# Time-mixing recurrence, ternary feed-forward, context attention and top-three mixture of experts

A Trainium2 kernel in raw Bass, and a series of changes to it. Each change is traced through the code, then its result is given.

Each compute engine runs `passage` over 25 slots per group of two batch rows. A passage works on three groups at once: experts for group `g`, the layer stage for `g + 1` and the recurrence for `g + 2`. Two opening passages fill this pipeline and two closing ones drain it, with a register loop `Fori` between them. TensorE multiplies expert and router operands in three passes over high and low float32r halves. ScalarE makes high halves and activations, while Pool and VectorE make low halves, statistics, scans and the router. Counting semaphores order all buffers and banks, and most thresholds in a passage are a multiple of the group index plus an offset.

## The inputs

The reference program's inputs, by name, type and shape:

~~~text
x: float32 [16, 128, 256]
ctx_2048: float32 [16, 128, 256]
mask_BxSx4224_bf0: bool [16, 128, 528]
g_xattn: float32 [2]
g_ffn: float32 [2]
L0_xattn_w: float32 [256]
L0_xattn_u: float32 [256]
L0_ffn_up_weight: float32 [1024, 256]
L0_ffn_down_weight: float32 [256, 1024]
L0_ffn_up_scale: float32 [1024]
L0_ffn_down_scale: float32 [256]
L0_ffn_output_scale: float32 [1]
L1_xattn_wq: float32 [256, 256]
L1_xattn_wk: float32 [256, 256]
L1_xattn_wv: float32 [256, 256]
L1_xattn_wo: float32 [256, 256]
L1_ffn_W1: float32 [7, 256, 256]
L1_ffn_Wg: float32 [7, 256, 256]
L1_ffn_W2: float32 [7, 256, 256]
L1_ffn_Ws1: float32 [256, 256]
L1_ffn_Wsg: float32 [256, 256]
L1_ffn_Ws2: float32 [256, 256]
L1_ffn_gate_w: float32 [256, 7]
L1_ffn_gate_b: float32 [7]
L1_ffn_biases: float32 [7]
~~~

## The kernel

This version passes the check below. Parts that the changes do not touch are left out, as marked.

~~~python
import concourse.bass as bass
from concourse import mybir
from contextlib import ExitStack
from types import SimpleNamespace
F32 = mybir.dt.float32
F32R = mybir.dt.float32r
ALU = mybir.AluOpType
ACT = mybir.ActivationFunctionType
AX_X = mybir.AxisListType.X
P = 128
EPS = 1e-5
NEVER = -1e30
TOP_K = 3
SLOTS = 25
RING = 3
ROUTER_STEPS = 16
KTR, YTR = 3, 13
LTR1, UP, DN = 1, (2, 3, 4, 5), (4, 5, 6, 7)
LTR2, QKV_Q, QKV_K, QKV_V = 9, 11, 11, 12
SCORE, PTR, PV, OTR, WO, LTR3 = 14, 16, 18, 19, 21, 23
GATE = 1
def flamingo_kernel(nc, x, ctx_in, ctxT_in, g_xattn, g_ffn, w_in, w_cols, u_cols, upT_in, downT_in, up_cols,
                    down_scale, output_scale, wqT_in, wkT_in, wvT_in, woT_in, W1, Wg, W2, Ws1, Wsg,
                    Ws2, gate_w, gate_b, biases, out):
    B, T, D = x.shape
    C = D // P
    H = upT_in.shape[1]
    M = H // P
    NE = W1.shape[0] + 1
    NR = W1.shape[0]
    G = 2
    NG = B // G
    N = G * T
    PAIRS = M // 2
    assert T == P and C == 2 and NE == 8 and N * 2 == 512
    ctx = ExitStack()
    with ctx:
        def sb(name, shape, dt=F32):
            return ctx.enter_context(nc.sbuf_tensor(name, shape, dt))
        def bank(name):
            return ctx.enter_context(nc.psum_tensor(name, [P, 512], F32))
# ... lines 42 to 50 left out
        att_lo = sb("att_lo", [P, 4, C, D], F32R)
        gate_raw = sb("gate_raw", [P, C, NE])
        gate_hi = sb("gate_hi", [P, C, NE], F32R)
        gate_lo = sb("gate_lo", [P, C, NE], F32R)
        ident = sb("ident", [P, P])
        wu = sb("wu", [P, 2, C])
        chan = sb("chan", [P, 6, C])
        decay = sb("decay", [P, C, G, T])
        ramp = sb("ramp", [P, D])
        time_col = sb("time_col", [P, 1])
        gates_raw = sb("gates_raw", [P, 5])
        gates = sb("gates", [P, 4])
        half_gate = sb("half_gate", [P, 1])
        down_row = sb("down_row", [P, D])
        up_col = sb("up_col", [P, M])
        router_bias = sb("router_bias", [P, 2, NE])
        earlier = sb("earlier", [P, NE, NE])
        minus_half = sb("minus_half", [P, G])
        eps = sb("eps", [P, G])
        xw = sb("xw", [P, G, D])
        vT = sb("vT", [P, C, G, T])
        ea = sb("ea", [P, C, G, T])
        eb = sb("eb", [P, C, G, T])
        p_state = sb("p_state", [P, 1 + C * N])
        q_state = sb("q_state", [P, 1 + C * N])
        p_late, q_late = p_state[:, 0:C * N], q_state[:, 0:C * N]
        xwn = p_late.rearrange("p (b d) -> p b d", b=G)
        stat_w = sb("stat_w", [P, G, 6])
        mv_w = sb("mv_w", [P, G, 2])
        rstd_w = sb("rstd_w", [P, 2, G])
        x1 = sb("x1", [P, G, D])
        stat_1 = sb("stat_1", [P, G, 6])
        mv_1 = sb("mv_1", [P, G, 2])
        rstd_1 = sb("rstd_1", [P, 2, G])
        x23 = sb("x23", [P, G, D])
        xfn = sb("xfn", [P, G, D])
        att = xfn
# ... lines 88 to 123 left out
        SIGNS = len(pieces)
# ... lines 125 to 128 left out
        LAYER_PIECES = len(pieces)
# ... lines 130 to 149 left out
        s = SimpleNamespace(**{n: ctx.enter_context(nc.semaphore(n)) for n in names})
        def wait(eng, sem, value):
            if not (isinstance(value, int) and value <= 0):
                eng.wait_ge(sem, value)
# ... lines 154 to 157 left out
        def group(g):
            return bass.ds(g * G, G)
        def f32(ap):
            return ap.bitcast(F32)
        def flat(ap):
            return ap.rearrange("p a b -> p (a b)")
        def flat3(ap):
            return ap.rearrange("p a b c -> p (a b c)")
        landed = (s.ld_piece0, s.ld_piece1, s.ld_piece2)
        def piece_of(layer, slot):
            if layer:
                return LAYER_PIECES + slot
            return slot - 1 if 1 <= slot <= LAYER_PIECES else len(pieces)
        block = ctx.enter_context(nc.Block())
        @block.sync
        def _(sp):
            def load_wkv(g):
                for c in range(C):
                    sp.dma_start(vT[:, c], ctxT_g[:, c, group(g), :]).then_inc(s.ld_v, 16)
                sp.dma_start(xw[:], x_g[:, group(g), :]).then_inc(s.ld_x, 16)
            def load_ctx(g):
                for c in range(C):
                    sp.dma_start(ctxT_a[:, c], ctxT_g[:, c, group(g), :]).then_inc(s.ld_ctxT, 16)
                sp.dma_start(ctx_a[:], ctx_g[:, group(g), :]).then_inc(s.ld_ctx, 16)
            def next_ctx(f):
                sp.wait_ge(s.kc_lo, f + 1)
                sp.wait_ge(s.vc_lo, f + 1)
                load_ctx(f + 1)
            def next_wkv(g):
                sp.wait_ge(s.x1_ready, g + 1)
                load_wkv(g + 1)
            def store(g):
                sp.wait_ge(s.acc_done, NE * g + NE)
                sp.dma_start(out_g[:, group(g), :], acc[:]).then_inc(s.stored, 16)
            def load_piece(n):
                if n >= RING:
                    if n - RING < SIGNS:
                        sp.wait_ge(s.sign_done, n - RING + 1)
                    else:
                        sp.wait_ge(s.split_lo_done, n - RING - SIGNS + 1)
                sp.dma_start(work[:, n % RING].rearrange("p (c n) -> p c n", c=2), pieces[n]).then_inc(landed[n % RING], 16)
# ... lines 199 to 231 left out
            for g in range(NG - 3, NG):
                store(g)
            sp.wait_ge(s.stored, 16 * NG)
        @block.tensor
        def _(pe):
            def transpose8(dst, src):
                for c in range(C):
                    for b in range(G):
                        last = nc.tensor.transpose(dst[:, (c * G + b) * P:(c * G + b + 1) * P],
                                                   src[:, b, c * P:(c + 1) * P], ident[:])
                return last
            def three_pass(dst, pairs):
                steps = [ops for (ah, al), (bh, bl) in pairs for ops in ((ah, bh), (al, bh), (ah, bl))]
                for i, (a, b) in enumerate(steps):
                    last = nc.tensor.matmul(dst, a, b, start=(i == 0), stop=(i == len(steps) - 1))
                return last
            def weights_by_tokens(dst, hi, lo, col0, mh, ml):
                for n in range(2):
                    cols = slice(col0 + n * P, col0 + (n + 1) * P)
                    last = three_pass(dst[:, n * N:(n + 1) * N],
                                      [((hi[:, d, cols], lo[:, d, cols]), (mh[:, d], ml[:, d])) for d in range(C)])
                return last
            def tokens_by_weights(dst, mh, ml, hi, lo):
                for b in range(G):
                    tok = slice(b * P, (b + 1) * P)
                    last = three_pass(dst[:, b * D:(b + 1) * D],
                                      [((mh[:, d, tok], ml[:, d, tok]), (hi[:, d], lo[:, d])) for d in range(C)])
                return last
            def expert_slot(g, slot):
                e, part = divmod(slot, 3)
                if slot < 3 * NE and part == 0:
                    if e == 0:
                        pe.wait_ge(s.xmh_ready, g + 1)
                        pe.wait_ge(s.xml_ready, g + 1)
                    wait(pe, s.act_done, NE * g + max(e - 1, 0))
                    weights_by_tokens(bank_h1[e % 2], moe_hi[:, e, 0], moe_lo[:, e, 0], 0, xmh, xml).then_inc(s.h1_done, 1)
                elif slot < 3 * NE and part == 1:
                    wait(pe, s.gated_ready, NE * g + max(e - 1, 0))
                    weights_by_tokens(bank_h2[e % 2], moe_hi[:, e, 1], moe_lo[:, e, 1], 0, xmh, xml).then_inc(s.h2_done, 1)
                    if slot == GATE:
                        wait(pe, s.acc_done, NE * g)
                        for b in range(G):
                            tok = slice(b * P, (b + 1) * P)
                            last = three_pass(bank_out[:, b * NE:(b + 1) * NE],
                                              [((xmh[:, d, tok], xml[:, d, tok]), (gate_hi[:, d], gate_lo[:, d]))
                                               for d in range(C)])
                        last.then_inc(s.logits_done, 1)
                else:
                    d = e - 1
                    if d < 0:
                        return
                    pe.wait_ge(s.glo_ready, NE * g + d + 1)
                    if d == 0:
                        pe.wait_ge(s.r_step, ROUTER_STEPS * g + 1)
                    else:
                        pe.wait_ge(s.acc_done, NE * g + d)
                    tokens_by_weights(bank_out, gated_hi[:, d % 2], gated_lo[:, d % 2],
                                      moe_hi[:, d, 2], moe_lo[:, d, 2]).then_inc(s.out_done, 1)
            def wkv_slot(g, slot):
                if slot == KTR:
                    pe.wait_ge(s.w_ramped, g + 1)
                    wait(pe, s.xh_ready, 2 * g - 1)
                    wait(pe, s.xl_ready, 2 * g - 1)
                    transpose8(side[0], xwn).then_inc(s.ktr_done, 1)
                if slot == YTR:
                    pe.wait_ge(s.y_ready, g + 1)
                    wait(pe, s.kh_ready, g)
                    wait(pe, s.kl_ready, g)
                    for b in range(G):
                        for c in range(C):
# ... lines 302 to 304 left out
            def layer_slot(f, slot, beside_wkv):
                if slot == LTR1:
                    pe.wait_ge(s.xn_ready, 3 * f + 1)
                    wait(pe, s.xmh_ready, f)
                    wait(pe, s.xml_ready, f)
                    transpose8(side[0], xfn).then_inc(s.ltr1_done, 1)
                for p in range(PAIRS):
# ... lines 312 to 380 left out
                if slot == LTR3:
                    pe.wait_ge(s.xn_ready, 3 * f + 3)
                    transpose8(side[0], xfn).then_inc(s.ltr3_done, 1)
            def passage(g, experts, layer, wkv):
                for slot in range(SLOTS):
                    if experts:
                        expert_slot(g, slot)
                    if wkv:
                        wkv_slot(g + 2, slot)
                    if layer:
                        layer_slot(g + 1, slot, wkv)
            pe.wait_ge(s.ident_ready, 2)
            passage(-2, False, False, True)
            pe.wait_ge(s.sign_done, SIGNS)
            pe.wait_ge(s.split_lo_done, LAYER_PIECES - SIGNS)
            passage(-1, False, True, True)
            pe.wait_ge(s.gate_lo_ready, 1)
            pe.wait_ge(s.split_lo_done, len(splits))
            passage(0, True, True, True)
            with pe.Fori(1, NG - 2) as g:
                passage(g, True, True, True)
            passage(NG - 2, True, True, False)
            passage(NG - 1, True, False, False)
        @block.scalar
        def _(act):
            def expert_slot(g, slot):
                e, part = divmod(slot, 3)
                if slot >= 3 * NE:
                    return
                if part == 0:
                    act.wait_ge(s.h1_done, NE * g + e + 1)
                    wait(act, s.glo_ready, NE * g + max(e - 1, 0))
                    nc.scalar.activation(act_buf[:, e % 2], bank_h1[e % 2][:], ACT.Tanh, scale=0.5).then_inc(s.tanh_done, 1)
                if part == 1:
                    act.wait_ge(s.gated_ready, NE * g + e + 1)
                    wait(act, s.out_done, NE * g + max(e - 1, 0))
                    nc.scalar.activation(flat(gated_hi[:, e % 2]), act_buf[:, e % 2], ACT.Copy).then_inc(s.ghi_ready, 1)
                if slot == 3:
                    act.wait_ge(s.r_centred, g + 1)
                    nc.scalar.activation(prb[:, 1], prb[:, 0], ACT.Exp).then_inc(s.r_exp, 1)
            def wkv_slot(g, slot):
                if slot == KTR:
                    act.wait_ge(s.ktr_done, g + 1)
                    if isinstance(g, int) and g == 0:
                        act.wait_ge(s.chan_step, 7)
                    for dst, row in ((ea, 3), (eb, 4)):
                        for c in range(C):
                            last = nc.scalar.activation(flat(dst[:, c]), side[0][:, c * N:(c + 1) * N], ACT.Exp,
                                                        bias=chan[:, row, c:c + 1])
                    last.then_inc(s.exp_done, 1)
            def split_hi(dst, src, done, scale=1.0):
                nc.scalar.activation(dst, src, ACT.Copy, scale=scale).then_inc(done, 1)
            def layer_slot(f, slot):
# ... lines 434 to 436 left out
                if slot == UP[0]:
                    act.wait_ge(s.ld_ctxT, 16 * C * (f + 1))
                    wait(act, s.score_done, f)
                    split_hi(flat3(kh[:, 0]), flat3(ctxT_a[:]), s.kc_hi)
                    act.wait_ge(s.ld_ctx, 16 * (f + 1))
                    wait(act, s.pv_done, f)
                    split_hi(flat(vh[:, 0]), flat(ctx_a[:]), s.vc_hi)
                for p in range(PAIRS):
                    if slot == UP[p]:
                        act.wait_ge(s.up_done, PAIRS * f + p + 1)
                        wait(act, s.hid_lo_ready, PAIRS * f + p)
                        for k in range(2):
                            last = nc.scalar.activation(hid[:, k * N:(k + 1) * N], side[2][:, k * N:(k + 1) * N],
                                                        ACT.Relu, scale=up_col[:, 2 * p + k:2 * p + k + 1])
                        last.then_inc(s.hid_ready, 1)
                        act.wait_ge(s.hid_ready, PAIRS * f + p + 1)
                        wait(act, s.dn_done, PAIRS * f + p - 1)
                        split_hi(flat(hid_hi[:, p % 2]), hid[:], s.hid_hi_ready)
                if slot == LTR2:
# ... lines 456 to 489 left out
            def split_piece(n):
                act.wait_ge(landed[n % RING], 16 * (n // RING + 1))
                split_hi(splits[n - SIGNS][0], work[:, n % RING].rearrange("p (c n) -> p c n", c=2), s.split_hi_done)
            def passage(g, experts, layer, wkv):
                for slot in range(SLOTS):
                    if experts:
                        expert_slot(g, slot)
                    if wkv:
                        wkv_slot(g + 2, slot)
                    if layer:
                        layer_slot(g + 1, slot)
                    if not experts and SIGNS <= piece_of(layer, slot) < len(pieces):
                        split_piece(piece_of(layer, slot))
            act.wait_ge(s.chan_step, 1)
            nc.scalar.activation(chan[:, 5], chan[:, 5], ACT.Exp).then_inc(s.chan_step, 1)
            act.wait_ge(s.ld_gates, 48)
            nc.scalar.activation(gates[:], gates_raw[:, 0:4], ACT.Tanh).then_inc(s.gates_ready, 1)
            passage(-2, False, False, True)
            act.wait_ge(s.ld_upcol, 16)
            act.wait_ge(s.ld_gatew, 16)
            split_hi(flat(gate_hi[:]), flat(gate_raw[:]), s.gate_hi_ready)
            passage(-1, False, True, True)
            passage(0, True, True, True)
            with act.Fori(1, NG - 2) as g:
                passage(g, True, True, True)
            passage(NG - 2, True, True, False)
            passage(NG - 1, True, False, False)
        @block.gpsimd
        def _(pool):
            def rstd(mv, rv, step, ready_in, count, ready):
                pool.wait_ge(ready_in, count)
                nc.gpsimd.tensor_tensor(rv[:, 0], mv[:, :, 1], eps[:], ALU.add).then_inc(step, 1)
                pool.wait_ge(step, count)
                nc.gpsimd.tensor_tensor(rv[:, 1], rv[:, 0], minus_half[:], ALU.pow).then_inc(ready, 1)
            def expert_slot(g, slot):
                e, part = divmod(slot, 3)
                if slot < 3 * NE and part == 1:
                    pool.wait_ge(s.ghi_ready, NE * g + e + 1)
                    nc.gpsimd.tensor_tensor(flat(gated_lo[:, e % 2]), act_buf[:, e % 2], flat(f32(gated_hi[:, e % 2])),
                                            ALU.subtract).then_inc(s.glo_ready, 1)
            def wkv_slot(g, slot):
                if slot == 0:
                    rstd(mv_w, rstd_w, s.w_rv, s.w_mv, g + 1, s.w_rstd)
                if slot == 1:
                    pool.wait_ge(s.w_norm, g + 1)
                    for b in range(G):
                        last = nc.gpsimd.tensor_tensor(xwn[:, b], xwn[:, b], ramp[:], ALU.add)
                    last.then_inc(s.w_ramped, 1)
                if slot == KTR + 2:
                    pool.wait_ge(s.den_ready, g + 1)
                    nc.gpsimd.tensor_tensor(flat3(eb[:]), flat3(eb[:]), flat3(vT[:]), ALU.mult).then_inc(s.ebv_ready, 1)
                    pool.wait_ge(s.ebv_ready, g + 1)
                    pool.wait_ge(s.p_scanned, g + 1)
                    nc.gpsimd.tensor_tensor(p_late, p_late, flat3(eb[:]), ALU.add).then_inc(s.num_ready, 1)
                if slot == YTR:
                    rstd(mv_1, rstd_1, s.rv1_step, s.mv1_step, g + 1, s.rstd1_ready)
            def layer_slot(f, slot):
# ... lines 547 to 550 left out
                for p in range(PAIRS):
                    if slot == UP[p]:
                        pool.wait_ge(s.hid_hi_ready, PAIRS * f + p + 1)
                        nc.gpsimd.tensor_tensor(flat(hid_lo[:, p % 2]), hid[:], flat(f32(hid_hi[:, p % 2])),
                                                ALU.subtract).then_inc(s.hid_lo_ready, 1)
                if slot == UP[-1]:
                    pool.wait_ge(s.kc_hi, f + 1)
                    nc.gpsimd.tensor_tensor(flat3(kl[:, 0]), flat3(ctxT_a[:]), flat3(f32(kh[:, 0])),
                                            ALU.subtract).then_inc(s.kc_lo, 1)
                    pool.wait_ge(s.vc_hi, f + 1)
                    nc.gpsimd.tensor_tensor(flat(vl[:, 0]), flat(ctx_a[:]), flat(f32(vh[:, 0])),
                                            ALU.subtract).then_inc(s.vc_lo, 1)
            def split_piece(n):
                hi, lo = splits[n - SIGNS]
                pool.wait_ge(s.split_hi_done, n - SIGNS + 1)
                nc.gpsimd.tensor_tensor(lo, work[:, n % RING].rearrange("p (c n) -> p c n", c=2), f32(hi),
                                        ALU.subtract).then_inc(s.split_lo_done, 1)
            def passage(g, experts, layer, wkv):
                for slot in range(SLOTS):
                    if experts:
                        expert_slot(g, slot)
                    if wkv:
                        wkv_slot(g + 2, slot)
                    if layer:
                        layer_slot(g + 1, slot)
                    if not experts and SIGNS <= piece_of(layer, slot) < len(pieces):
                        split_piece(piece_of(layer, slot))
            nc.gpsimd.memset(minus_half[:], -0.5).then_inc(s.consts_pool, 1)
            nc.gpsimd.memset(eps[:], EPS).then_inc(s.consts_pool, 1)
            nc.gpsimd.iota(time_col[:], pattern=[[0, 1]], base=0, channel_multiplier=-1,
                           allow_small_or_imprecise_dtypes=True).then_inc(s.consts_pool, 1)
            nc.gpsimd.memset(ident[:], 0.0).then_inc(s.ident_ready, 1)
            pool.wait_ge(s.ident_ready, 1)
            nc.gpsimd.affine_select(out=ident[:], in_=ident[:], compare_op=ALU.not_equal, fill=1.0, base=0,
                                    pattern=[[-1, P]], channel_multiplier=1).then_inc(s.ident_ready, 1)
            nc.gpsimd.memset(router_bias[:], NEVER).then_inc(s.bias_fill, 1)
            nc.gpsimd.memset(gate_raw[:], 0.0).then_inc(s.bias_fill, 1)
            nc.gpsimd.memset(earlier[:], 0.0).then_inc(s.consts_pool, 1)
            pool.wait_ge(s.consts_pool, 4)
            for e in range(1, NE):
                last = nc.gpsimd.memset(earlier[:, e, 0:e], 1.0)
            last.then_inc(s.consts_pool, 1)
            pool.wait_ge(s.ramp_ready, 1)
            passage(-2, False, False, True)
            pool.wait_ge(s.gate_hi_ready, 1)
            nc.gpsimd.tensor_tensor(flat(gate_lo[:]), flat(gate_raw[:]), flat(f32(gate_hi[:])),
                                    ALU.subtract).then_inc(s.gate_lo_ready, 1)
            passage(-1, False, True, True)
            passage(0, True, True, True)
            with pool.Fori(1, NG - 2) as g:
                passage(g, True, True, True)
            passage(NG - 2, True, True, False)
            passage(NG - 1, True, False, False)
        @block.vector
        def _(dve):
            def stats(src, stat, mv, stat_done, mv_done, count):
                for b in range(G):
                    last = nc.vector.bn_stats(stat[:, b], src[:, b])
                last.then_inc(stat_done, 1)
                dve.wait_ge(s.ident_ready, 2)
                dve.wait_ge(stat_done, count)
                for b in range(G):
                    last = nc.vector.bn_aggr(mv[:, b], stat[:, b])
                last.then_inc(mv_done, 1)
            def normalise(dst, src, mv, rv, done):
                for b in range(G):
                    last = nc.vector.tensor_scalar(dst[:, b], src[:, b], mv[:, b, 0:1], rv[:, 1, b:b + 1],
                                                   ALU.subtract, ALU.mult)
                last.then_inc(done, 1)
            def split_lo(dst, src, hi, done):
                nc.vector.tensor_tensor(dst, src, hi, ALU.subtract).then_inc(done, 1)
            def router(g, slot):
                base = ROUTER_STEPS * g
                def step(k, ins):
                    ins.then_inc(s.r_step, 1)
                    dve.wait_ge(s.r_step, base + k)
                logits, expo, probs, biased, rank, chosen = (prb[:, i] for i in range(6))
                def by_expert(col):
                    return col.unsqueeze(2).to_broadcast([P, G, NE])
                def bias(i):
                    return router_bias[:, i].unsqueeze(1).to_broadcast([P, G, NE])
                if slot == GATE:
                    dve.wait_ge(s.logits_done, g + 1)
                    step(1, nc.vector.tensor_tensor(logits, bank_out[:, 0:G * NE].rearrange("p (b e) -> p b e", b=G),
                                                    bias(0), ALU.add))
                    step(2, nc.vector.reduce_max(red[:, 0], logits, AX_X))
                    nc.vector.tensor_tensor(logits, logits, by_expert(red[:, 0]), ALU.subtract).then_inc(s.r_centred, 1)
                if slot == GATE + 3:
                    dve.wait_ge(s.r_exp, g + 1)
                    step(3, nc.vector.reduce_sum(red[:, 1], expo, AX_X))
                    step(4, nc.vector.reciprocal(red[:, 2], red[:, 1]))
                    step(5, nc.vector.tensor_tensor(probs, expo, by_expert(red[:, 2]), ALU.mult))
                    step(6, nc.vector.tensor_tensor(biased, probs, bias(1), ALU.add))
                    other = biased.unsqueeze(2).to_broadcast([P, G, NE, NE])
                    own = biased.unsqueeze(3).to_broadcast([P, G, NE, NE])
                    step(7, nc.vector.tensor_tensor(cmp_gt[:], other, own, ALU.is_gt))
                    step(8, nc.vector.tensor_tensor(cmp_eq[:], other, own, ALU.is_equal))
                    step(9, nc.vector.tensor_tensor(cmp_eq[:], cmp_eq[:], earlier[:].unsqueeze(1).to_broadcast([P, G, NE, NE]),
                                                    ALU.mult))
                    step(10, nc.vector.tensor_tensor(cmp_gt[:], cmp_gt[:], cmp_eq[:], ALU.add))
                    step(11, nc.vector.reduce_sum(rank, cmp_gt[:], AX_X))
                    step(12, nc.vector.scalar_tensor_tensor(chosen, rank, float(TOP_K), probs, ALU.is_lt, ALU.mult))
                    step(13, nc.vector.reduce_sum(red[:, 3], chosen, AX_X))
                    step(14, nc.vector.reciprocal(red[:, 4], red[:, 3]))
                    step(15, nc.vector.tensor_scalar(red[:, 4], red[:, 4], half_gate[:], None, ALU.mult))
                    step(16, nc.vector.tensor_tensor(wgt[:], chosen, by_expert(red[:, 4]), ALU.mult))
                    nc.vector.tensor_copy(wgt[:, :, NE - 1], half_gate[:].to_broadcast([P, G])).then_inc(s.wgt_ready, 1)
            def expert_slot(g, slot):
                e, part = divmod(slot, 3)
                if slot < 3 * NE and part == 0:
                    dve.wait_ge(s.tanh_done, NE * g + e + 1)
                    nc.vector.scalar_tensor_tensor(act_buf[:, e % 2], act_buf[:, e % 2], 1.0, bank_h1[e % 2][:],
                                                   ALU.add, ALU.mult).then_inc(s.act_done, 1)
                if slot < 3 * NE and part == 1:
                    dve.wait_ge(s.h2_done, NE * g + e + 1)
                    dve.wait_ge(s.act_done, NE * g + e + 1)
                    nc.vector.tensor_tensor(act_buf[:, e % 2], act_buf[:, e % 2], bank_h2[e % 2][:],
                                            ALU.mult).then_inc(s.gated_ready, 1)
                d = e - 1
                if (part == 2 or slot == 3 * NE) and d >= 0:
                    dve.wait_ge(s.out_done, NE * g + d + 1)
                    if d == 0:
                        dve.wait_ge(s.wgt_ready, g + 1)
                        wait(dve, s.stored, 16 * g)
                    else:
                        dve.wait_ge(s.acc_done, NE * g + d)
                    for b in range(G):
                        last = nc.vector.scalar_tensor_tensor(acc[:, b], bank_out[:, b * D:(b + 1) * D], wgt[:, b, d:d + 1],
                                                              (x23 if d == 0 else acc)[:, b], ALU.mult, ALU.add)
                    last.then_inc(s.acc_done, 1)
                router(g, slot)
            def wkv_slot(g, slot):
# ... lines 683 to 688 left out
                if slot == KTR + 1:
                    dve.wait_ge(s.exp_done, g + 1)
                    nc.vector.tensor_tensor_scan(q_state[:, 1:], flat3(decay[:]), flat3(ea[:]), 0.0, ALU.mult,
                                                 ALU.add).then_inc(s.q_scanned, 1)
                    dve.wait_ge(s.q_scanned, g + 1)
                    nc.vector.tensor_tensor(q_late, q_late, flat3(eb[:]), ALU.add).then_inc(s.den_ready, 1)
                if slot == KTR + 2:
                    dve.wait_ge(s.ld_v, 16 * C * (g + 1))
                    nc.vector.tensor_tensor(flat3(ea[:]), flat3(ea[:]), flat3(vT[:]), ALU.mult).then_inc(s.eav_ready, 1)
                    dve.wait_ge(s.eav_ready, g + 1)
                    nc.vector.tensor_tensor_scan(p_state[:, 1:], flat3(decay[:]), flat3(ea[:]), 0.0, ALU.mult,
                                                 ALU.add).then_inc(s.p_scanned, 1)
                for i in range(2):
                    if slot == KTR + 4 + i:
# ... lines 703 to 706 left out
                if slot == KTR + 7:
                    dve.wait_ge(s.num_ready, g + 1)
                    dve.wait_ge(s.den_inv, 2 * g + 2)
                    nc.vector.tensor_tensor(flat3(ea[:]), p_late, q_late, ALU.mult).then_inc(s.y_raw, 1)
                    dve.wait_ge(s.y_raw, g + 1)
                    nc.vector.tensor_copy(ea[:, :, :, 0], vT[:, :, :, 0]).then_inc(s.y_ready, 1)
                if slot == YTR:
                    dve.wait_ge(s.ytr_done, g + 1)
                    nc.vector.scalar_tensor_tensor(flat(x1[:]), side[1][:], gates[:, 0:1], flat(xw[:]), ALU.mult,
                                                   ALU.add).then_inc(s.x1_ready, 1)
                    dve.wait_ge(s.x1_ready, g + 1)
                    stats(x1, stat_1, mv_1, s.stat1_step, s.mv1_step, g + 1)
            def layer_slot(f, slot):
                if slot == 0:
                    dve.wait_ge(s.rstd1_ready, f + 1)
                    wait(dve, s.ltr3_done, f)
                    normalise(xfn, x1, mv_1, rstd_1, s.xn_ready)
                if slot == LTR1:
                    dve.wait_ge(s.xh_ready, 2 * f + 1)
                    split_lo(flat(xl[:]), side[0][:], flat(f32(xh[:])), s.xl_ready)
                if slot == DN[-1]:
                    dve.wait_ge(s.dn_done, PAIRS * f + PAIRS)
                    nc.vector.tensor_tensor(x23[:], side[1][:].rearrange("p (b d) -> p b d", b=G),
                                            down_row[:].unsqueeze(1).to_broadcast([P, G, D]), ALU.mult).then_inc(s.ffn_scaled, 1)
                    dve.wait_ge(s.ffn_scaled, f + 1)
                    nc.vector.tensor_tensor(x23[:], x23[:], x1[:], ALU.add).then_inc(s.x2_ready, 1)
                    dve.wait_ge(s.x2_ready, f + 1)
                    stats(x23, stat_f, mv_f, s.f_stat, s.f_mv, 2 * f + 1)
# ... lines 735 to 740 left out
                if slot == QKV_Q:
                    dve.wait_ge(s.qh_ready, f + 1)
                    nc.vector.scalar_tensor_tensor(flat(ql), side[2][:], float(D) ** -0.5, flat(f32(qh)), ALU.mult,
                                                   ALU.subtract).then_inc(s.ql_ready, 1)
                if slot == QKV_K:
# ... lines 746 to 750 left out
                if slot == SCORE:
                    dve.wait_ge(s.score_done, f + 1)
                    nc.vector.reduce_max(row_max[:, 0], side[2][:].rearrange("p (b k) -> p b k", b=G), AX_X).then_inc(s.max_ready, 1)
                    dve.wait_ge(s.max_ready, f + 1)
                    nc.vector.tensor_scalar(row_max[:, 1], row_max[:, 0], -1.0, None, ALU.mult).then_inc(s.negmax_ready, 1)
                if slot == PTR:
                    dve.wait_ge(s.exp_p_done, f + 1)
# ... lines 758 to 760 left out
                if slot == OTR:
                    dve.wait_ge(s.oh_ready, f + 1)
                    split_lo(flat(ol), side[2][:], flat(f32(oh)), s.ol_ready)
                if slot == WO:
                    dve.wait_ge(s.wo_done, f + 1)
                    nc.vector.scalar_tensor_tensor(flat(x23[:]), side[1][:], gates[:, 1:2], flat(x23[:]), ALU.mult,
                                                   ALU.add).then_inc(s.x3_ready, 1)
                    dve.wait_ge(s.x3_ready, f + 1)
                    stats(x23, stat_f, mv_f, s.f_stat, s.f_mv, 2 * f + 2)
                if slot == WO + 1:
                    dve.wait_ge(s.f_rstd, 2 * f + 2)
                    normalise(xfn, x23, mv_f, rstd_f, s.xn_ready)
                if slot == LTR3:
                    dve.wait_ge(s.xmh_ready, f + 1)
                    split_lo(flat(xml[:]), side[0][:], flat(f32(xmh[:])), s.xml_ready)
            def sign_piece(n):
                dve.wait_ge(landed[n % RING], 16 * (n // RING + 1))
                raw = work[:, n % RING]
                wait(dve, s.sign_done, n)
                nc.vector.tensor_scalar(hid[:], raw, 0.0, None, ALU.is_lt).then_inc(s.sign_neg, 1)
                dve.wait_ge(s.sign_neg, n + 1)
                nc.vector.scalar_tensor_tensor(signs[n], raw.rearrange("p (c n) -> p c n", c=2), 0.0,
                                               hid[:].rearrange("p (c n) -> p c n", c=2), ALU.is_gt,
                                               ALU.subtract).then_inc(s.sign_done, 1)
            def passage(g, experts, layer, wkv):
                for slot in range(SLOTS):
                    if experts:
                        expert_slot(g, slot)
                    if wkv:
                        wkv_slot(g + 2, slot)
                    if layer:
                        layer_slot(g + 1, slot)
                    if not experts and piece_of(layer, slot) < SIGNS:
                        sign_piece(piece_of(layer, slot))
            w_col, u_col = wu[:, 0], wu[:, 1]
            dve.wait_ge(s.ld_wu, 32)
            nc.vector.tensor_scalar(chan[:, 5], w_col, 0.0, None, ALU.min).then_inc(s.chan_step, 1)
            dve.wait_ge(s.chan_step, 2)
            nc.vector.tensor_scalar(chan[:, 0], w_col, 0.0, None, ALU.max).then_inc(s.chan_step, 1)
            dve.wait_ge(s.chan_step, 3)
            nc.vector.tensor_scalar(chan[:, 1], chan[:, 0], -1.0, None, ALU.mult).then_inc(s.chan_step, 1)
            dve.wait_ge(s.chan_step, 4)
            nc.vector.tensor_tensor(chan[:, 2], chan[:, 1], u_col, ALU.max).then_inc(s.chan_step, 1)
            dve.wait_ge(s.chan_step, 5)
            nc.vector.tensor_tensor(chan[:, 3], chan[:, 1], chan[:, 2], ALU.subtract).then_inc(s.chan_step, 1)
            nc.vector.tensor_tensor(chan[:, 4], u_col, chan[:, 2], ALU.subtract).then_inc(s.chan_step, 1)
            dve.wait_ge(s.ld_ramp, 16)
            dve.wait_ge(s.consts_pool, 5)
            nc.vector.tensor_scalar(ramp[:], ramp[:], 0.0, time_col[:], ALU.max, ALU.mult).then_inc(s.ramp_ready, 1)
            nc.vector.memset(decay[:], 1.0).then_inc(s.decay_step, 1)
            dve.wait_ge(s.decay_step, 1)
            for c in range(C):
                last = nc.vector.tensor_scalar(flat(decay[:, c]), flat(decay[:, c]), chan[:, 5, c:c + 1], None, ALU.mult)
            last.then_inc(s.decay_step, 1)
            dve.wait_ge(s.decay_step, 2)
            nc.vector.memset(decay[:, :, :, 0], 0.0).then_inc(s.decay_step, 1)
            nc.vector.memset(q_state[:, 0:1], 1.0).then_inc(s.decay_step, 1)
            dve.wait_ge(s.decay_step, 4)
            dve.wait_ge(s.gates_ready, 1)
            nc.vector.tensor_scalar(half_gate[:], gates[:, 3:4], 0.5, None, ALU.mult).then_inc(s.scales_ready, 1)
            dve.wait_ge(s.ld_drow, 16)
            nc.vector.tensor_scalar(down_row[:], down_row[:], gates_raw[:, 4:5], gates[:, 2:3], ALU.mult,
                                    ALU.mult).then_inc(s.scales_ready, 1)
            dve.wait_ge(s.scales_ready, 2)
            passage(-2, False, False, True)
            dve.wait_ge(s.ld_rbias, 32)
            passage(-1, False, True, True)
            passage(0, True, True, True)
            with dve.Fori(1, NG - 2) as g:
                passage(g, True, True, True)
            passage(NG - 2, True, True, False)
            passage(NG - 1, True, False, False)
def kernel(**inputs):
    import numpy as _np
    import concourse.bacc as _bacc
    from concourse import mybir as _mybir
    from concourse.bass_utils import run_bass_kernel_spmd as _run
    layout = [
        ("x", inputs["x"]),
        ("ctx_in", inputs["ctx_2048"]),
        ("ctxT_in", _np.transpose(inputs["ctx_2048"], (0, 2, 1))),
        ("g_xattn", inputs["g_xattn"]), ("g_ffn", inputs["g_ffn"]),
        ("w_in", inputs["L0_xattn_w"]),
        ("w_cols", _np.transpose(inputs["L0_xattn_w"].reshape(-1, P))),
        ("u_cols", _np.transpose(inputs["L0_xattn_u"].reshape(-1, P))),
        ("upT_in", _np.transpose(inputs["L0_ffn_up_weight"])),
        ("downT_in", _np.transpose(inputs["L0_ffn_down_weight"])),
# ... lines 848 to 858 left out
    for name, a in layout:
        a = _np.ascontiguousarray(a)
        arrays[f"in_{name}"] = a
        args[name] = nc.dram_tensor(f"in_{name}", a.shape, _mybir.dt.from_np(a.dtype), kind="ExternalInput").ap()
    args["out"] = nc.dram_tensor("out_0", inputs["x"].shape, _mybir.dt.float32, kind="ExternalOutput").ap()
# ... lines 864 to 866 left out
~~~

## The check

Each version is built for the chip and then run in the instruction-level simulator with its race detector on. The run must end, and the outputs must be finite and agree with the reference within bounds. A version can fail by a data race (a PSUM bank conflict among them), a semaphore race, a deadlock, NaN or inf, wrong values, a read of memory that it has not written, or a refusal by the build. The simulator fills memory that was never written with NaN and refuses most reads of bytes that still belong to an earlier tile.

## Change 1, to the kernel above

~~~diff
--- before.py
+++ after.py
@@ -396,8 +396,7 @@
             passage(-1, False, True, True)
             pe.wait_ge(s.gate_lo_ready, 1)
             pe.wait_ge(s.split_lo_done, len(splits))
-            passage(0, True, True, True)
-            with pe.Fori(1, NG - 2) as g:
+            with pe.Fori(0, NG - 2) as g:
                 passage(g, True, True, True)
             passage(NG - 2, True, True, False)
             passage(NG - 1, True, False, False)
@@ -509,8 +508,7 @@
             act.wait_ge(s.ld_gatew, 16)
             split_hi(flat(gate_hi[:]), flat(gate_raw[:]), s.gate_hi_ready)
             passage(-1, False, True, True)
-            passage(0, True, True, True)
-            with act.Fori(1, NG - 2) as g:
+            with act.Fori(0, NG - 2) as g:
                 passage(g, True, True, True)
             passage(NG - 2, True, True, False)
             passage(NG - 1, True, False, False)
@@ -518,7 +516,8 @@
         def _(pool):
             def rstd(mv, rv, step, ready_in, count, ready):
                 pool.wait_ge(ready_in, count)
-                nc.gpsimd.tensor_tensor(rv[:, 0], mv[:, :, 1], eps[:], ALU.add).then_inc(step, 1)
+                pool.wait_ge(s.ident_ready, 2)
+                nc.gpsimd.tensor_scalar(rv[:, 0], mv[:, :, 1], EPS, 1.0, ALU.add, ALU.mult).then_inc(step, 1)
                 pool.wait_ge(step, count)
                 nc.gpsimd.tensor_tensor(rv[:, 1], rv[:, 0], minus_half[:], ALU.pow).then_inc(ready, 1)
             def expert_slot(g, slot):
@@ -596,8 +595,7 @@
             nc.gpsimd.tensor_tensor(flat(gate_lo[:]), flat(gate_raw[:]), flat(f32(gate_hi[:])),
                                     ALU.subtract).then_inc(s.gate_lo_ready, 1)
             passage(-1, False, True, True)
-            passage(0, True, True, True)
-            with pool.Fori(1, NG - 2) as g:
+            with pool.Fori(0, NG - 2) as g:
                 passage(g, True, True, True)
             passage(NG - 2, True, True, False)
             passage(NG - 1, True, False, False)
@@ -825,8 +823,7 @@
             passage(-2, False, False, True)
             dve.wait_ge(s.ld_rbias, 32)
             passage(-1, False, True, True)
-            passage(0, True, True, True)
-            with dve.Fori(1, NG - 2) as g:
+            with dve.Fori(0, NG - 2) as g:
                 passage(g, True, True, True)
             passage(NG - 2, True, True, False)
             passage(NG - 1, True, False, False)
~~~

The change folds the separate `passage(0, True, True, True)` into `Fori(0, NG - 2)` on four engines, and makes `rstd` add `EPS` as an immediate, with an extra wait on `ident_ready`. Two things are to be checked: whether every wait in `expert_slot` computed from the loop register is right when `g` is 0, and whether `rv[:, 0]` holds variance plus `EPS` before the `pow` reads it.

`wait` drops only a Python int at or below 0, so with a register it always emits the wait. At `g` 0 the lowest values are `NE * g + max(e - 1, 0)`, which runs from 0 to 6, and `wait(pe, s.acc_done, NE * g)` and `wait(dve, s.stored, 16 * g)`, both 0. A `wait_ge` for 0 passes on any count. Waits such as `NE * g + e + 1` become 1 to 8 against the eight increments of one passage. `Fori(0, NG - 2)` covers 0 to `NG - 3`, the old passage 0 plus the old loop, so the first place holds.

The new `tensor_scalar` computes `(mv + EPS) * 1.0` and increments `step`. Then `pool.wait_ge(step, count)` stands before the `pow` that reads `rv[:, 0]`. Its other operand, `minus_half`, is one of the four writes counted by `pool.wait_ge(s.consts_pool, 4)`. The added wait for `ident_ready` 2 is met by the `memset` and `affine_select` that Pool issues before `passage(-2, False, False, True)`. So `pow` reads variance plus `EPS`.

Verdict: it passes the check.

Result: the version passed the check.

## Change 2, on top of change 1

~~~diff
--- before.py
+++ after.py
@@ -66,7 +66,6 @@
         router_bias = sb("router_bias", [P, 2, NE])
         earlier = sb("earlier", [P, NE, NE])
         minus_half = sb("minus_half", [P, G])
-        eps = sb("eps", [P, G])
         xw = sb("xw", [P, G, D])
         vT = sb("vT", [P, C, G, T])
         ea = sb("ea", [P, C, G, T])
@@ -515,8 +514,8 @@
         @block.gpsimd
         def _(pool):
             def rstd(mv, rv, step, ready_in, count, ready):
+                pool.wait_ge(s.ident_ready, 2)
                 pool.wait_ge(ready_in, count)
-                pool.wait_ge(s.ident_ready, 2)
                 nc.gpsimd.tensor_scalar(rv[:, 0], mv[:, :, 1], EPS, 1.0, ALU.add, ALU.mult).then_inc(step, 1)
                 pool.wait_ge(step, count)
                 nc.gpsimd.tensor_tensor(rv[:, 1], rv[:, 0], minus_half[:], ALU.pow).then_inc(ready, 1)
@@ -575,7 +574,6 @@
                     if not experts and SIGNS <= piece_of(layer, slot) < len(pieces):
                         split_piece(piece_of(layer, slot))
             nc.gpsimd.memset(minus_half[:], -0.5).then_inc(s.consts_pool, 1)
-            nc.gpsimd.memset(eps[:], EPS).then_inc(s.consts_pool, 1)
             nc.gpsimd.iota(time_col[:], pattern=[[0, 1]], base=0, channel_multiplier=-1,
                            allow_small_or_imprecise_dtypes=True).then_inc(s.consts_pool, 1)
             nc.gpsimd.memset(ident[:], 0.0).then_inc(s.ident_ready, 1)
@@ -585,7 +583,7 @@
             nc.gpsimd.memset(router_bias[:], NEVER).then_inc(s.bias_fill, 1)
             nc.gpsimd.memset(gate_raw[:], 0.0).then_inc(s.bias_fill, 1)
             nc.gpsimd.memset(earlier[:], 0.0).then_inc(s.consts_pool, 1)
-            pool.wait_ge(s.consts_pool, 4)
+            pool.wait_ge(s.consts_pool, 3)
             for e in range(1, NE):
                 last = nc.gpsimd.memset(earlier[:, e, 0:e], 1.0)
             last.then_inc(s.consts_pool, 1)
@@ -803,7 +801,7 @@
             nc.vector.tensor_tensor(chan[:, 3], chan[:, 1], chan[:, 2], ALU.subtract).then_inc(s.chan_step, 1)
             nc.vector.tensor_tensor(chan[:, 4], u_col, chan[:, 2], ALU.subtract).then_inc(s.chan_step, 1)
             dve.wait_ge(s.ld_ramp, 16)
-            dve.wait_ge(s.consts_pool, 5)
+            dve.wait_ge(s.consts_pool, 4)
             nc.vector.tensor_scalar(ramp[:], ramp[:], 0.0, time_col[:], ALU.max, ALU.mult).then_inc(s.ramp_ready, 1)
             nc.vector.memset(decay[:], 1.0).then_inc(s.decay_step, 1)
             dve.wait_ge(s.decay_step, 1)
~~~

The change deletes the `eps` buffer and its memset, swaps the first two waits in `rstd`, and lowers both `consts_pool` thresholds by one. Two things are to be checked: whether no remaining instruction refers to `eps`, and whether each `consts_pool` threshold equals the number of increments that must land before `earlier` is overwritten and `time_col` is read.

In the version it starts from, `rstd` already adds the Python constant `EPS` as an immediate in `nc.gpsimd.tensor_scalar(rv[:, 0], mv[:, :, 1], EPS, 1.0, ALU.add, ALU.mult)`. The buffer `eps` was named only by its `sb` line and its memset among the printed lines, and both go. The two swapped waits sit on one queue before that instruction, and both must pass in either order. `ident_ready` reaches 2 from Pool's own setup, ahead of every passage, so no circle forms.

`consts_pool` is now raised by the memset of `minus_half`, the `iota` into `time_col` and the zero memset of `earlier`: three increments. `pool.wait_ge(s.consts_pool, 3)` needs all three, so the zeros are finished before any 1.0 memset is issued. The last 1.0 memset brings the fourth and final increment, and `dve.wait_ge(s.consts_pool, 4)` needs exactly that many. `time_col` is therefore complete when `ramp` is scaled, and neither threshold exceeds what Pool supplies.

Verdict: it passes the check.

Result: the version passed the check.

## Change 3, on top of change 1

~~~diff
--- before.py
+++ after.py
@@ -396,7 +396,8 @@
             passage(-1, False, True, True)
             pe.wait_ge(s.gate_lo_ready, 1)
             pe.wait_ge(s.split_lo_done, len(splits))
-            with pe.Fori(0, NG - 2) as g:
+            passage(0, True, True, True)
+            with pe.Fori(1, NG - 2) as g:
                 passage(g, True, True, True)
             passage(NG - 2, True, True, False)
             passage(NG - 1, True, False, False)
@@ -516,8 +517,7 @@
         def _(pool):
             def rstd(mv, rv, step, ready_in, count, ready):
                 pool.wait_ge(ready_in, count)
-                pool.wait_ge(s.ident_ready, 2)
-                nc.gpsimd.tensor_scalar(rv[:, 0], mv[:, :, 1], EPS, 1.0, ALU.add, ALU.mult).then_inc(step, 1)
+                nc.gpsimd.tensor_tensor(rv[:, 0], mv[:, :, 1], eps[:], ALU.add).then_inc(step, 1)
                 pool.wait_ge(step, count)
                 nc.gpsimd.tensor_tensor(rv[:, 1], rv[:, 0], minus_half[:], ALU.pow).then_inc(ready, 1)
             def expert_slot(g, slot):
~~~

The change writes passage 0 separately again on the tensor engine alone, and returns the addition in `rstd` to a `tensor_tensor` with `eps`, without the `ident_ready` wait. Two things are to be checked: whether the tensor engine's semaphore counts match those of engines still looping from 0, and whether the memset of `eps` has finished before `rstd` first reads it.

TensorE runs `passage(0, True, True, True)` with a Python 0 and then `Fori(1, NG - 2)` over 1 to `NG - 3`, which makes `NG - 2` passages. The other three engines loop over 0 to `NG - 3`, also `NG - 2`. In each passage TensorE raises `h1_done`, `h2_done` and `out_done` eight times and `logits_done` once, whether `g` is an int or a register. Consumers wait for `NE * g + e + 1`, which is 1 to 8 at 0 and starts at 9 for `g` 1. The only difference in TensorE's printed waits is that `wait` drops thresholds of 0, which would pass anyway. The counts match.

In Pool's setup `minus_half`, `eps`, `time_col` and the zeroed `earlier` each raise `consts_pool` once. The fifth increment is issued only behind `pool.wait_ge(s.consts_pool, 4)`, so reaching 4 takes all four writes, `eps` included. The first `rstd` is at slot 0 of `passage(-2, False, False, True)`, later on the same queue. The dropped wait counted only writes of `ident`, which `rstd` does not read, so `eps` is complete at its first read.

Verdict: it passes the check.

Result: the version passed the check.

## Change 4, on top of change 2

~~~diff
--- before.py
+++ after.py
@@ -66,6 +66,7 @@
         router_bias = sb("router_bias", [P, 2, NE])
         earlier = sb("earlier", [P, NE, NE])
         minus_half = sb("minus_half", [P, G])
+        eps = sb("eps", [P, G])
         xw = sb("xw", [P, G, D])
         vT = sb("vT", [P, C, G, T])
         ea = sb("ea", [P, C, G, T])
@@ -772,7 +773,6 @@
             def sign_piece(n):
                 dve.wait_ge(landed[n % RING], 16 * (n // RING + 1))
                 raw = work[:, n % RING]
-                wait(dve, s.sign_done, n)
                 nc.vector.tensor_scalar(hid[:], raw, 0.0, None, ALU.is_lt).then_inc(s.sign_neg, 1)
                 dve.wait_ge(s.sign_neg, n + 1)
                 nc.vector.scalar_tensor_tensor(signs[n], raw.rearrange("p (c n) -> p c n", c=2), 0.0,
~~~

The change declares `eps` again without a memset and removes the wait on `sign_done` at the start of each `sign_piece`. Two things are to be checked: whether no instruction reads the unwritten `eps`, and whether the preceding piece's `scalar_tensor_tensor` is ordered to finish reading `hid` before the next `tensor_scalar` overwrites it.

The restored `eps` line reserves two floats per partition and nothing more. In `rstd` the addition is a `tensor_scalar` whose operand is the immediate `EPS`, a Python constant, and the following `pow` takes `rv[:, 0]` and `minus_half`. The unwritten buffer is not an operand there, so that place does no harm.

In `sign_piece(0)` the `tensor_scalar` writes `hid` and raises `sign_neg`; the `scalar_tensor_tensor` then reads all of `hid` and raises `sign_done`. `sign_piece(1)` writes all of `hid` again. Its remaining wait ahead of that write is `landed[1]` at 16, raised by a DMA that `load_piece` issues without looking at `sign_done`, because 1 is below `RING`. The wait on `sign_neg` for 1 covers the first write of `hid`, not the read after it.

So piece 1's write follows piece 0's read by queue order alone. The Trainium skill's VectorE page says the drain between ops is a start-to-start gap and not a data-visibility fence. The overwrite of `hid` is unsynchronised with that read.

Verdict: it fails with a data race.

Result: the version failed with a data race.

~~~text
RaceCondition: Single-core race (core 0)
WRITE(hid) without proper synchronization with prior op READ(hid) which is DVE instruction #22, but this WRITE is only synchronized with DVE instructions through #21.
Prior Instruction I-2669 : DVE TensorScalarPtr wait:S[sign_neg]>=1 out=[dt.float32r@up_sign_set:[[2048, 128], [1024, 2], [1, 256]]] in=[dt.float32@work_set:[[1536, 128], [1, 512]], 0, dt.float32@hid_set:[[512, 128], [1, 512]]] op0=AluOpType.is_gt reverse0=False op1=AluOpType.subtract reverse1=False apply_transpose=False is_tensor_scalar_addr=False is_scalar_tensor_tensor=True is_tensor_tensor_scan=False negate_second_output=False  update:S[sign_done]++1
[cut]
~~~

## Change 5, on top of change 1

~~~diff
--- before.py
+++ after.py
@@ -516,8 +516,7 @@
         def _(pool):
             def rstd(mv, rv, step, ready_in, count, ready):
                 pool.wait_ge(ready_in, count)
-                pool.wait_ge(s.ident_ready, 2)
-                nc.gpsimd.tensor_scalar(rv[:, 0], mv[:, :, 1], EPS, 1.0, ALU.add, ALU.mult).then_inc(step, 1)
+                nc.gpsimd.tensor_tensor(rv[:, 0], mv[:, :, 1], eps[:], ALU.add).then_inc(step, 1)
                 pool.wait_ge(step, count)
                 nc.gpsimd.tensor_tensor(rv[:, 1], rv[:, 0], minus_half[:], ALU.pow).then_inc(ready, 1)
             def expert_slot(g, slot):
~~~

The change returns the addition in `rstd` to a `tensor_tensor` with `eps` and drops the `ident_ready` wait there, leaving all four loops starting at 0. Two things are to be checked: whether the memset of `eps` is ordered before the first `rstd` reads it, and whether no later Pool access relied on the removed `ident_ready` wait for its ordering.

Pool's setup raises `consts_pool` from the memset of `minus_half`, the memset of `eps`, the `iota` and the zero memset of `earlier`. Then it executes `pool.wait_ge(s.consts_pool, 4)`. The only further increment, from the 1.0 memsets, is issued behind that wait, so a count of 4 means all four writes are done. The first `rstd` runs at slot 0 of `passage(-2, False, False, True)`, further along the same queue. Its `tensor_tensor` thus reads a finished `eps`, and its `pow` a finished `minus_half`.

`ident_ready` is raised twice, by the memset of `ident` and by `affine_select`, both Pool instructions. The second keeps its own `pool.wait_ge(s.ident_ready, 1)`. The zero memset of `earlier` is issued after `affine_select`. Each Pool core takes its instructions in order, and an instruction completes only when all eight cores are done, so `consts_pool` at 4 already implies `ident_ready` at 2. The removed wait therefore ordered nothing more. TensorE, which transposes with `ident`, retains `pe.wait_ge(s.ident_ready, 2)`.

Verdict: it passes the check.

Result: the version passed the check.

## Change 6, to the kernel above

~~~diff
--- before.py
+++ after.py
@@ -805,7 +805,7 @@
             nc.vector.tensor_tensor(chan[:, 3], chan[:, 1], chan[:, 2], ALU.subtract).then_inc(s.chan_step, 1)
             nc.vector.tensor_tensor(chan[:, 4], u_col, chan[:, 2], ALU.subtract).then_inc(s.chan_step, 1)
             dve.wait_ge(s.ld_ramp, 16)
-            dve.wait_ge(s.consts_pool, 5)
+            dve.wait_ge(s.consts_pool, 4)
             nc.vector.tensor_scalar(ramp[:], ramp[:], 0.0, time_col[:], ALU.max, ALU.mult).then_inc(s.ramp_ready, 1)
             nc.vector.memset(decay[:], 1.0).then_inc(s.decay_step, 1)
             dve.wait_ge(s.decay_step, 1)
@@ -825,8 +825,7 @@
             passage(-2, False, False, True)
             dve.wait_ge(s.ld_rbias, 32)
             passage(-1, False, True, True)
-            passage(0, True, True, True)
-            with dve.Fori(1, NG - 2) as g:
+            with dve.Fori(0, NG - 2) as g:
                 passage(g, True, True, True)
             passage(NG - 2, True, True, False)
             passage(NG - 1, True, False, False)
~~~

The change lowers the vector engine's setup wait on `consts_pool` from 5 to 4 and folds its passage 0 into `Fori(0, NG - 2)`, leaving the other engines as they were. Two things are to be checked: whether the vector engine's register-computed waits are right when `g` is 0, and whether the 1.0 memsets of `earlier` are ordered before `router` reads it.

With `g` 0 in the register, `base` is 0 and `step` waits for 1 to 16, matching its sixteen increments per passage. `NE * g + e + 1` gives 1 to 8, `NE * g + d` gives 1 to 7, and `wait(dve, s.stored, 16 * g)` becomes a wait for 0, which passes. The recurrence gets 2 and the layer gets 1. The loop makes `NG - 2` trips, equal to passage 0 plus 1 to `NG - 3` on the other engines. The register waits are right.

`consts_pool` gets its fifth increment from the last 1.0 memset, issued after Pool has seen 4. A count of 4 covers `time_col` and the zeros, but not the ones. `router` first reads `earlier` at slot 4 of passage 0. In `passage(-2, False, False, True)`, at slot `KTR + 7`, VectorE passes `dve.wait_ge(s.num_ready, g + 1)`, raised by a Pool add issued after those memsets. By the Trainium skill's GPSIMD page, each core finishes its share before starting the next instruction, and completion needs all eight cores. The ones are written before `router` reads them.

Verdict: it passes the check.

Result: the version passed the check.

## Change 7, on top of change 5

~~~diff
--- before.py
+++ after.py
@@ -584,7 +584,7 @@
             nc.gpsimd.memset(router_bias[:], NEVER).then_inc(s.bias_fill, 1)
             nc.gpsimd.memset(gate_raw[:], 0.0).then_inc(s.bias_fill, 1)
             nc.gpsimd.memset(earlier[:], 0.0).then_inc(s.consts_pool, 1)
-            pool.wait_ge(s.consts_pool, 4)
+            pool.wait_ge(s.consts_pool, 3)
             for e in range(1, NE):
                 last = nc.gpsimd.memset(earlier[:, e, 0:e], 1.0)
             last.then_inc(s.consts_pool, 1)
~~~

The change lowers Pool's wait on `consts_pool` before the 1.0 memsets of `earlier` from 4 to 3, leaving the four preceding increments in place. Two things are to be checked: whether the zero memset of `earlier` is ordered before the 1.0 memsets write the same bytes, and whether the writes of `eps` and `minus_half` are ordered before `rstd` reads them.

Four instructions raise `consts_pool` before the wait: the memsets of `minus_half` and `eps`, the `iota` into `time_col`, and the zero memset of `earlier`, in that order. With the threshold at 3 the first three satisfy it while the zero memset may still be running. The next instruction, for `e` 1, writes 1.0 into `earlier[:, 1, 0:1]`, which lies inside the 64 floats per partition that are being zeroed. The one other wait ahead of that write, `pool.wait_ge(s.ident_ready, 1)`, covers the memset of `ident`, issued before the zero memset. No semaphore orders the two writes of `earlier`.

`minus_half` and `eps` raise the first two of the three counted increments, and `rstd` starts only in the passages behind this wait, so that place holds.

The Trainium skill's GPSIMD page has each core finish its share of an instruction before the next, on the same sixteen partitions. A chip would therefore write zeros, then ones. The race detector requires a semaphore between the two writes, and the fourth increment is no longer awaited.

Verdict: it fails with a data race.

Result: the version failed with a data race.

~~~text
RaceCondition: Single-core race (core 0)
WRITE(earlier) without proper synchronization with prior op WRITE(earlier) which is Pool instruction #13, but this WRITE is only synchronized with Pool instructions through #9.
Prior Instruction I-2345 :  PL Memset out=[dt.float32@earlier_set:[[64, 128], [1, 64]]] mode=Const constant=0  update:S[consts_pool]++1
Current Instruction I-2347 :  PL Memset wait:S[consts_pool]>=3 out=[dt.float32@earlier_set+8:[[64, 128], [1, 1]]] mode=Const constant=1065353216 
~~~
